# A change to a kernel

A Trainium2 kernel in raw Bass. Each change is traced through the code before it is run; then its result is given, and at the end why.

## The inputs

From the reference program:

~~~python
kernel_name = 'mk_macaron_d1_jaxref_r8_cd50b3'
~~~

The reference program's inputs, by name, type and shape:

~~~text
L0_attn_x: float32 [8, 512, 128]
L0_attn_time_mix_k: float32 [1, 1, 128]
L0_attn_time_mix_v: float32 [1, 1, 128]
L0_attn_time_mix_r: float32 [1, 1, 128]
L0_attn_time_decay: float32 [128]
L0_attn_time_first: float32 [128]
L0_attn_Wk: float32 [128, 128]
L0_attn_Wv: float32 [128, 128]
L0_attn_Wr: float32 [128, 128]
L0_attn_Wo: float32 [128, 128]
L0_ffn_gate_w: float32 [128, 8]
L0_ffn_w1: float32 [8, 128, 512]
L0_ffn_w3: float32 [8, 128, 512]
L0_ffn_w2: float32 [8, 512, 128]
~~~

## The kernel

This version passes the check below. Parts that the changes do not touch are left out, as marked.

~~~python
from collections import Counter, namedtuple
from contextlib import ExitStack
import concourse.bass as bass
from concourse import mybir
ALU = mybir.AluOpType
ACT = mybir.ActivationFunctionType
AX = mybir.AxisListType
F32 = mybir.dt.float32
F16 = mybir.dt.float16
BF16 = mybir.dt.bfloat16
I32 = mybir.dt.int32
U8 = mybir.dt.uint8
P = 128
B, S, D = 8, 512, 128
E, F, TOPK = 8, 512, 2
FC = F // P
JU = S // P
T = 128
FIRST = ((2,), (2,), (2,), (2,))
SECOND = ((2, 2), (2, 1), (1,))
PASSES = FIRST + SECOND
UNITS = tuple(n for units in PASSES for n in units)
R1 = sum(len(units) for units in FIRST)
RUNS = len(UNITS)
PASS = tuple(i for i, units in enumerate(PASSES) for _ in units)
OPEN = tuple(r + 1 < RUNS and PASS[r + 1] == PASS[r] for r in range(RUNS))
MORE = tuple(r > 0 and OPEN[r - 1] for r in range(RUNS))
SET = tuple(i if i < len(FIRST) else i - len(FIRST) for i in PASS)
SETS = max(SET) + 1
U0 = tuple(sum(UNITS[0 if r < R1 else R1:r]) for r in range(RUNS))
UG = max(UNITS)
JG = UG * JU
PASS_STEPS = tuple((sum(units) * S * TOPK + E * (T - 1)) // T for units in PASSES)
FULL = tuple(-((E * (T - 1) - u * S * TOPK) // T) for u in UNITS)
STEPS = tuple(FULL[r] if OPEN[r] else PASS_STEPS[PASS[r]] - MORE[r] * FULL[r - 1] for r in range(RUNS))
SINGLES = E + 1
PAIRS = tuple(0 if OPEN[r] or MORE[r] else (STEPS[r] - SINGLES) // 2 for r in range(RUNS))
NQ = tuple(SINGLES + PAIRS[r] if PAIRS[r] else (STEPS[r] + 1) // 2 for r in range(RUNS))
START = tuple(sum(STEPS[:r]) for r in range(RUNS + 1))
PSTART = tuple(sum(PASS_STEPS[:PASS[r]]) for r in range(RUNS))
PEND = tuple(sum(PASS_STEPS[:PASS[r] + 1]) for r in range(RUNS))
QSTART = tuple(sum(NQ[:r]) for r in range(RUNS + 1))
ROWS = tuple(max(PASS_STEPS[PASS[r]] for r in range(RUNS) if SET[r] == g) * T for g in range(SETS))
TILES = START[RUNS]
assert all(len(units) <= 2 for units in PASSES) and sum(UNITS[:R1]) == sum(UNITS[R1:]) == B
assert all(OPEN[r] or MORE[r] or STEPS[r] == 2 * PAIRS[r] + SINGLES for r in range(RUNS))
UPW, DNW = 4 * F // 2, FC * D
WORDS = UPW + DNW
EPS = 1e-5
WS = 64.0
MAGIC = 0x5F3759DF
NEG = -1e30
BIG = 3e38
STEEP = 60.0
XSLOTS = 3
SLOTS = 6
YSLOTS = 10
RING = 6
SKEW = 3
FILLED_FIRST = 2
FILL = 256
PACE = 64
NORM = ("stats", "rsqrt", "norm", "hi", "lo", "turn", "xnT", "logits", "keep")
MIX = ("combine", "mstats", "mrsqrt", "mnorm", "hi_m", "lo_m", "turn_m", "xT", "pk", "k", "pv", "v", "peak", "pr", "r",
       "gaps", "exps", "sum_a", "sum_b", "weigh", "divide", "divide2", "att", "out", "add")
CHOOSE = ("pick", "pick2", "count", "place", "place2", "scatter", "tiles", "weights")
FINISH = ("combine", "write")
MIX_DONE = MIX.index("att") + 1
NEEDS = {"turn": ("norm",), "pv": ("xT",), "pr": ("xT",), "peak": ("k",), "gaps": ("peak",), "sum_a": ("exps", "v"),
         "sum_b": ("exps",), "divide": ("weigh", "r"), "scatter": ("place2",), "tiles": ("place2",),
         "weights": ("pick2",)}
HOLDS = [("turn", "A", "xnT"), ("turn_m", "A", "xT"), ("pv", "A", "v"), ("out", "A", "add"), ("count", "A", "place2"),
         ("logits", "B", "keep"), ("pk", "B", "k"), ("pr", "B", "r"), ("count", "B", "place"),
         ("xnT", "xnT", "keep"), ("pick", "routing", "weights"), ("peak", "gaps", "exps"), ("exps", "exps", "weigh"),
         ("sum_a", "sums", "att")]
WORK = {"dve": {"combine": 2.6, "stats": 1.3, "mstats": 1.3, "rsqrt": 2.2, "mrsqrt": 2.2, "lo": 0.7, "lo_m": 0.7,
                "peak": 2.0, "gaps": 1.4, "sum_a": 1.9, "sum_b": 1.9, "weigh": 1.4, "divide": 1.6, "divide2": 1.8,
                "att": 1.6, "add": 0.7, "pick": 1.7, "pick2": 1.8, "place": 2.3, "place2": 2.0, "tiles": 0.9,
                "weights": 0.2},
        "act": {"norm": 1.7, "mnorm": 1.7, "hi": 0.6, "hi_m": 0.6, "xnT": 0.6, "keep": 0.2, "xT": 1.0, "k": 0.6,
                "v": 0.6, "r": 0.6, "exps": 4.3},
        "pe": {"turn": 0.45, "logits": 0.9, "turn_m": 0.85, "pk": 1.3, "pv": 1.3, "pr": 1.3, "count": 0.9, "out": 0.9},
        "sp": {"write": 0.0, "scatter": 0.0}}
ENGINE = {step: eng for eng in WORK for step in WORK[eng]}
UP, TURN, DOWN, COPY_T, COPY_Y, SILU, H = 0.67, 0.055, 0.92, 0.3, 0.28, 0.6, 0.69
HOP, LAND, SEND, LOAD = 0.1, 4.0, 1.1, 3.0
SLIP = {"dve": 6.0, "act": 3.6, "pe": 2.0}
SPACE = 1.5
EARLY = -1
LEAD = 2
def tile_of(t):
    run = max(r for r in range(RUNS) if START[r] <= t)
    i = t - START[run]
    if i < 2 * PAIRS[run] or not PAIRS[run]:
        return QSTART[run] + i // 2, i % 2, min(2, STEPS[run] - i + i % 2)
    return QSTART[run] + i - PAIRS[run], 0, 1
TILE_OF = [tile_of(t) for t in range(TILES)]
NE = tuple(STEPS[r] if OPEN[r] or MORE[r] else NQ[r] for r in range(RUNS))
ESTART = tuple(sum(NE[:r]) for r in range(RUNS + 1))
FIRST_STEP = [next(t for t in range(TILES) if TILE_OF[t][0] == q) for q in range(QSTART[RUNS])]
def expert_of(t):
    run = max(r for r in range(RUNS) if START[r] <= t)
    return ESTART[run] + (TILE_OF[t][0] - QSTART[run] if PAIRS[run] else t - START[run])
def paired(t):
    return TILE_OF[t][2] == 2 and PAIRS[max(r for r in range(RUNS) if START[r] <= t)] > 0
def last_step(q):
    return FIRST_STEP[q] + TILE_OF[FIRST_STEP[q]][2] - 1
class Chain:
    def __init__(self, steps, run, unit, due, start, follows=()):
        self.steps, self.run, self.unit, self.due, self.start = steps, run, unit, due, start
        self.follows, self.ends = list(follows), {}
    def next(self):
        return self.steps[len(self.ends)] if len(self.ends) < len(self.steps) else None
    def end(self):
        return self.ends.get(self.steps[-1])
class Clock:
    def __init__(self):
        self.free = dict.fromkeys(("pe", "act", "dve", "sp", "pool"), 0.0)
        self.h, self.y, self.rT, self.turned = {}, {}, {}, {}
        self.rows = {0: 0.0}
        self.turn(0, 0.0)
    def turn(self, q, at):
        run, n = max(r for r in range(RUNS) if QSTART[r] <= q), TILE_OF[FIRST_STEP[q]][2]
        at = max(at, self.rows[run], self.rT.get(q - 1, 0.0))
        at += 2 * n * TURN
        self.free["act"] = self.rT[q] = max(self.free["act"], at + HOP) + n * COPY_T
        return at
    def tile(self, t):
        q, half, _ = TILE_OF[t]
        up1 = max(self.free["pe"], self.rT[q] + HOP, self.h.get(t - 2, 0.0) + HOP) + UP
        if t > SKEW:
            self.free["act"] = self.y[t - SKEW - 1] = max(self.free["act"], self.down + HOP) + COPY_Y
        turned = self.turn(q + 1, up1) if t + 1 < TILES and TILE_OF[t + 1][1] == 0 else up1
        up3 = turned + UP
        silu = max(self.free["act"], up1 + HOP) + SILU
        self.h[t] = self.free["dve"] = max(self.free["dve"], silu + HOP, up3 + HOP) + H
        self.free["act"], self.free["pe"] = silu, up3
        if t >= SKEW:
            self.free["pe"] = self.down = max(up3, self.y.get(t - SKEW - 1, 0.0) + HOP) + DOWN
def make_plan():
    chains, mixed, gathered = [], {}, {}
    def chain(*args):
        chains.append(Chain(*args))
        return chains[-1]
    def route(run, normed):
        chain(CHOOSE, run, 0, (START[run], 0), 0.0, normed)
    never = 1e9
    route(1, [])
    for run in range(2, R1):
        route(run, [chain(NORM, run, b, (START[run], 1), 0.0) for b in range(UNITS[run])])
    for g in range(R1):
        for b in range(UNITS[g]):
            u = U0[g] + b
            need = next(r for r in range(R1, RUNS) if U0[r] <= u < U0[r] + UNITS[r])
            mixed[u] = gathered[g, b] = chain(MIX, g, b, (START[need], 2 + u), never)
        for run in range(R1, RUNS):
            if U0[run] + UNITS[run] in range(U0[g] + 1, U0[g] + UNITS[g] + 1):
                route(run, [chain(NORM, run, b, (START[run], 1), 0.0, [mixed[U0[run] + b]])
                            for b in range(UNITS[run])])
    for run in range(R1, RUNS):
        for b in range(UNITS[run] if PEND[run] < TILES else 0):
            gathered[run, b] = chain(FINISH, run, b, (START[min(run + 2, RUNS - 1)], 3), never)
    plan, first, one = [], range(UNITS[0]), range(UNITS[1])
    def soon(run, *steps):
        plan.extend((EARLY, step, run, b) for step, b in steps)
    soon(0, *(("stats", b) for b in first), ("rsqrt", 0), ("split", 0))
    soon(0, *((step, b) for b in first for step in ("norm", "turn")[:2 - min(b, 1)]))
    soon(0, ("xnT", 0), ("hi", 0), ("lo", 0), ("split", 1))
    for b in first:
        soon(0, *((step, b + 1) for step in ("turn", "hi", "lo") if b + 1 in first), ("logits", b))
        soon(0, *[("split", 2)][:b + 1 not in first], ("keep", b))
        soon(0, *((step, b + 1) for step in ("xnT",) if b + 1 in first))
    soon(0, *((step, 0) for step in CHOOSE))
    soon(1, *(("stats", b) for b in one), ("rsqrt", 0))
    soon(0, *(("split", e) for e in range(3, E)))
    soon(1, *((step, b) for b in one for step in ("norm", "turn", "xnT", "hi", "lo", "logits", "keep")))
    clock, transfers, waiting = Clock(), [], []
    free, held, freed = clock.free, {}, {}
    normed = []
    left = {run: UNITS[run] * JU * TOPK for run in range(1, RUNS)}
    def scale_of(c):
        return next(o for o in chains if o.steps is NORM and (o.run, o.unit) == (c.run, UNITS[c.run] - 1))
    def other_unit_scaled(c, times):
        times.append(scale_of(c).ends.get("rsqrt"))
        return times[-1] is not None
    def ready(c):
        step, ends = c.next(), c.ends
        lane = [other for other in chains[:chains.index(c)] if other.steps is c.steps]
        if step is None or c.start == never or any(len(other.ends) <= len(ends) for other in lane):
            return None
        times = [c.start] + [ends[need] for need in NEEDS.get(step, c.steps[max(len(ends) - 1, 0):len(ends)])
                             if need in ends]
        if not ends:
            times += [other.end() for other in c.follows]
        if step == "xT":
            times += [other.ends.get("att") for other in lane[:-1]]
        if step == "keep":
            times += [other.ends.get("pick2") for other in chains if other.steps is CHOOSE and other.run < c.run]
        if step == "norm" and not other_unit_scaled(c, times):
            return None
# ... lines 201 to 227 left out
    def ask(at, due, name, run, units):
        waiting.append([due, at, name, run, [(b, j, c) for b in units for j in range(JU) for c in range(TOPK)]])
    def send(tile, until):
        while True:
# ... lines 232 to 246 left out
                if name == "gather":
                    gathered[run, transfers[-1][3]].start = free["pool"] + LAND
    def choose(limits):
        best = None
        for c in chains:
            at = ready(c)
            if at is None:
                continue
            step = c.next()
            eng = ENGINE[step]
            start = max(free[eng], at)
            if limits and eng in limits and start + WORK[eng][step] > limits[eng] and not (
                    start <= free[eng] + 0.05 and free[eng] <= limits[eng] - SLIP[eng] + 0.6):
                continue
            late = start - (free[eng] if limits else 0.0)
            key = (late > 0.15 if limits else start - min(c.due[0] > tile + LEAD, 1) * -1.0, c.due, chains.index(c))
            if best is None or key < best[0]:
                best = key, c, at
        return best and best[1:]
    for tile in range(TILES):
        clock.tile(tile)
        for run in range(RUNS):
            if tile == PEND[run] + SKEW:
                for b in range(UNITS[run]):
                    ask(free["pe"] + LAND, tile + (8 if run < R1 else 60) + 4 * MORE[run] + b, "gather", run, [b])
                    plan.append((tile, "gather", run, b))
        send(tile, free["pe"])
        begun = free["pe"]
        limits = {"dve": begun + SLIP["dve"], "act": begun + SLIP["act"], "pe": begun + SLIP["pe"]}
        found = choose(limits)
        while found:
            put(found[0], tile, found[1])
            found = choose(limits)
        while any(tile >= START[run] - LEAD and left[run] for run in left) or (
                tile == TILES - 1 and any(c.next() for c in chains)):
            found, sent = choose(None), len(transfers)
            if found:
                put(found[0], tile, found[1])
            send(tile, 1e8)
            assert found or len(transfers) > sent
    last = [(TILES, step, run, b) for run in range(RUNS) if PEND[run] == TILES
            for step in ("gather", "combine", "write") for b in range(UNITS[run])]
    return plan + last, transfers, clock
PLAN, TRANSFERS, _ = make_plan()
def count(steps, upto):
    order = [p[1:] for p in PLAN if p[1] in steps]
    return order.index(upto) + 1
def run_of(t):
    return max(r for r in range(RUNS) if START[r] <= t)
def wait(eng, sem, value):
    if not isinstance(value, int) or value > 0:
        eng.wait_ge(sem, value)
def in_order(tile, step, before_tiles=None):
    for _, name, run, b in (p for p in PLAN if p[0] == EARLY):
        step(name, run, b)
    if before_tiles:
        before_tiles()
    for t in range(TILES):
        tile(t)
        for _, name, run, b in (p for p in PLAN if p[0] == t):
            step(name, run, b)
def last_steps(step):
    for _, name, run, b in (p for p in PLAN if p[0] == TILES):
        step(name, run, b)
def macaron_kernel(nc, x, channel_vecs, att_w, gate, w1, w3, w2, out):
    with ExitStack() as ctx:
        def sb(name, shape, dt=F32):
            return ctx.enter_context(nc.sbuf_tensor(name, shape, dt))
        def ps(name, shape, dt=F32):
            return ctx.enter_context(nc.psum_tensor(name, shape, dt))
        def sem(name):
            return ctx.enter_context(nc.semaphore(name))
        rows_in = [nc.dram_tensor(f"rows_in{g}", (ROWS[g], 2 * D), F16, kind="Internal").ap() for g in range(SETS)]
        rows_out = [nc.dram_tensor(f"rows_out{g}", (ROWS[g], D), F32, kind="Internal").ap() for g in range(SETS)]
        xres = sb("xres", [P, B * JU, D])
        ffn_w = sb("ffn_w", [P, E, WORDS])
        shared = sb("shared", [P, 2 * E * F])
        gate_w = sb("gate_w", [P, E])
        att_raw = sb("att_raw", [P, 4, D])
        qkv_w = sb("qkv_w", [P, 6, 2, D], F16)
        vecs = sb("vecs", [P, 5])
        omix = sb("omix", [P, 3])
        wdec = sb("wdec", [P, 2])
        ident = sb("ident", [P, P])
        ident16 = sb("ident16", [P, P], F16)
        upper = sb("upper", [P, P], BF16)
        ones16 = sb("ones16", [P, P], BF16)
        zrow = sb("zrow", [P, 2 * D], F16)
        pace = sb("pace", [P, PACE], U8)
        e_desc = sb("e_desc", [P, JG, E])
        t_iota = sb("t_iota", [P, max(PASS_STEPS)])
        stats = sb("stats", [P, JU, 6])
        mv = sb("mv", [P, B, JU, 2])
        var = sb("var", [P, B, JU])
        bits = sb("bits", [P, B, JU], I32)
        rstd = sb("rstd", [P, B, JU])
        shift = sb("shift", [P, B, JU])
        nwt = sb("nwt", [P, B, JU])
        xn = sb("xn", [P, XSLOTS, JU, D])
        parts = sb("parts", [P, B * JU, 2 * D], F16)
        xnT = sb("xnT", [P, S])
        logit = sb("logit", [P, JG, E])
        rt = [sb(f"rt{i}", [P, JG, E]) for i in range(2)]
        picks = sb("picks", [P, TOPK, JG, E])
        placed = sb("placed", [P, TOPK, JG, E])
        mx = [sb(f"mx{i}", [P, JG]) for i in range(2)]
        kx = sb("kx", [P, JG])
        chosen = sb("chosen", [P, JG, E], BF16)
        one_s = sb("one_s", [P, E])
        nei = sb("nei", [P, 2, E], I32)
        neh = sb("neh", [P, 2, E], I32)
        kp = sb("kp", [P, 2, E])
        ends = sb("ends", [P, 3, 1 + E])
        pc = ends[:, 0, :]
        sc = sb("sc", [P, 1 + E])
        ne = sb("ne", [P, 5, E])
        left = sb("left", [P, 2, E])
        tcmp = sb("tcmp", [P, max(NE), 3, E], BF16)
        teid = sb("teid", [P, max(NE)])
        teii = sb("teii", [P, 2, max(NE)], I32)
        slotf = sb("slotf", [P, TOPK, JG])
        slot = sb("slot", [P, 2, B * JU], I32)
        wts = sb("wts", [P, 2, B * JU])
        ed = sb("ed", [P, 2, JG])
        eid = sb("eid", [P, ESTART[RUNS]], I32)
        rin = sb("rin", [P, SLOTS, 2, 2 * D], F16)
        rT = sb("rT", [P, 2, 2, 2 * T], F16)
        sil = sb("sil", [P, 2, FC * T])
        h = sb("h", [P, RING, FC * T])
        yrow = sb("yrow", [P, YSLOTS, D])
        yg = sb("yg", [P, UG, TOPK, JU, D])
        qkv_f = yg[:].rearrange("p b c j d -> p (b c j) d")[:, 0:6, :]
        xT = sb("xT", [P, 2, 2, S + 2], F16)
        kk = sb("kk", [P, 2, S])
        vv = sb("vv", [P, 2, S])
        tr = sb("tr", [P, 2, S])
        stage_w = shared[:].rearrange("p (a k f) -> p a k f", a=2, k=E)
        used = [0]
        def part(cols):
            used[0] += cols
            return shared[:, used[0] - cols:used[0]]
        pp, aa, bb = (part(S + 1) for _ in range(3))
        dd, mn, e1, kv, num, den, tm, att = (part(S) for _ in range(8))
        mxx, e2 = (part(2 * S).rearrange("p (a s) -> p a s", a=2) for _ in range(2))
        pa = [ps(f"pa{q}", [P, FC * T]) for q in range(2)]
        pb = [ps(f"pb{q}", [P, FC * T]) for q in range(2)]
        pT = ps("pT", [P, 2, 2 * T], F16)
        py = ps("py", [P, D])
        bkA = ps("bkA", [P, S])
        bkB = ps("bkB", [P, S])
        s_x = [sem(f"x_in{g}") for g in range(R1)]
        s_gate = sem("gate_in")
        s_vecs = sem("vecs_in")
        s_attw = sem("att_w_in")
        s_stage = [sem(f"stage_in{i}") for i in range(E)]
        s_w2 = sem("w2_in")
        s_zrow = sem("zrow_made")
        s_fill = [sem(f"rows_zeroed{g}") for g in range(SETS)]
        s_rest = [sem(f"more_rows_zeroed{g}") for g in range(SETS)]
        s_const = sem("const_made")
        s_uphi = sem("up_hi_made")
        s_uplo = sem("up_lo_made")
        s_qf = sem("qkv_folded")
        s_qhi = sem("qkv_hi_made")
        s_qlo = sem("qkv_lo_made")
        s_wexp = sem("decay_exp_made")
        s_chain = sem("dve_chain")
        s_rstd = sem("rstd_made")
        s_xn = sem("xn_made")
        s_hi = sem("parts_hi_made")
        s_lo = sem("parts_lo_made")
        s_afull = sem("bankA_full")
        s_aread = sem("bankA_read")
        s_bfull = sem("bankB_full")
        s_bread = sem("bankB_read")
        s_chosen = sem("chosen_made")
        s_ed = sem("gap_exp_made")
        s_slots = sem("slots_made")
        s_eid = sem("tile_experts_made")
        s_pace = sem("transfer_spaced")
        s_scat = [sem(f"scattered{g}") for g in range(SETS)]
        s_rin = [sem(f"tile_in{i}") for i in range(SLOTS)]
        s_turn = sem("tile_turned")
        s_rT = sem("tile_copied")
        s_up1 = sem("w1_up_done")
        s_up3 = sem("w3_up_done")
        s_sil = sem("silu_done")
        s_h = sem("h_made")
        s_y = sem("down_done")
        s_yrow = sem("y_copied")
        s_yst = [sem(f"y_stored{i}") for i in range(YSLOTS)]
        s_gat = [sem(f"gathered{b}") for b in range(UG)]
        s_comb = sem("combined")
        s_min = sem("minmax_made")
        s_exp = sem("exps_made")
        s_sums = sem("sums_made")
        s_att = sem("att_made")
        s_out = sem("out_stored")
        up_w = ffn_w[:, :, 0:UPW].bitcast(F16).rearrange("p e (a f) -> p e a f", a=4)
        block = ctx.enter_context(nc.Block())
        A_STEPS = ("turn", "turn_m", "pv", "out", "count")
        B_STEPS = ("logits", "pk", "pr", "count")
        NORMS = ("norm", "mnorm")
        RSQRTS = ("rsqrt", "mrsqrt")
        SPLITS = {"norm": "hi", "mnorm": "hi_m"}
        def units(run, b):
            u = U0[run] + b
            return u, slice(u * JU, (u + 1) * JU)
        def xn_slot(name, run, b):
            return (count(NORMS, (name, run, b)) - 1) % XSLOTS
        def scattered(run):
            return 16 * TOPK * JU * sum(UNITS[r] for r in range(run + 1) if SET[r] == SET[run])
        def pieces(g, start, end, size):
            return [(g, at, min(at + size, end)) for at in range(start, end, size)]
        fills = [pieces(g, 0, PASS_STEPS[g] * T, ROWS[g] if g < FILLED_FIRST else FILL) for g in range(SETS)]
        rests = [pieces(g, PASS_STEPS[g] * T, ROWS[g], FILL) for g in range(SETS)]
        @block.sync
        def _(sp):
            xv = x.rearrange("b (j p) d -> p (b j) d", p=P)
            ov = out.rearrange("b (j p) d -> p (b j) d", p=P)
            def load_x(g):
                js = slice(U0[g] * JU, (U0[g] + UNITS[g]) * JU)
                sp.dma_start(xres[:, js, :], xv[:, js, :]).then_inc(s_x[g], 16)
            def fill(piece, filled):
                g, start, end = piece
                rows = rows_in[g][start:end, :].rearrange("(r p) c -> p r c", p=P)
                sp.dma_start(rows, zrow[:, None, :].to_broadcast([P, (end - start) // P, 2 * D])).then_inc(filled[g], 16)
            def stage(e):
                for n, a in enumerate((w1, w3)):
                    sp.dma_start(stage_w[:, n, e, :], a[e, :, :]).then_inc(s_stage[e], 16)
            load_x(0)
            sp.dma_start(gate_w[:], gate).then_inc(s_gate, 16)
            sp.dma_start(vecs[:], channel_vecs).then_inc(s_vecs, 16)
            stage(0)
            stage(1)
            load_x(1)
            for e in range(2, E):
                stage(e)
            sp.wait_ge(s_zrow, 1)
            for piece in fills[0]:
                fill(piece, s_fill)
            sp.dma_start(att_raw[:], att_w).then_inc(s_attw, 16)
            for e in range(E):
                sp.dma_start(ffn_w[:, e, UPW:WORDS].rearrange("p (c d) -> p c d", d=D),
                             w2[e, :, :].rearrange("(c p) d -> p c d", p=P)).then_inc(s_w2, 16)
            for g in range(2, R1):
                load_x(g)
            for piece in fills[1]:
                fill(piece, s_fill)
            later = [(piece, s_fill) for g in range(2, SETS) for piece in fills[g]]
            later += [(piece, s_rest) for g in range(SETS) for piece in rests[g]]
            def load(q):
                t = FIRST_STEP[q]
                run, n = run_of(t), TILE_OF[t][2]
                if t == START[run]:
                    sp.wait_ge(s_scat[SET[run]], scattered(run))
                wait(sp, s_turn, q - SLOTS + 1)
                at = (t - PSTART[run]) * T
                sp.dma_start(rin[:, q % SLOTS, 0:n, :],
                             rows_in[SET[run]][at:at + n * T, :].rearrange("(n p) c -> p n c", p=P)
                             ).then_inc(s_rin[q % SLOTS], 16)
            def step(name, run, b):
                if name == "write":
                    u, js = units(run, b)
                    sp.wait_ge(s_comb, count(("combine",), ("combine", run, b)))
                    sp.dma_start(ov[:, js, :], xres[:, js, :]).then_inc(s_out, 16)
            for q in range(SLOTS):
                load(q)
            for t in range(TILES + SKEW + 1):
                if t < TILES and TILE_OF[t][1] == 0 and TILE_OF[t][0] + SLOTS < QSTART[RUNS]:
                    load(TILE_OF[t][0] + SLOTS)
                if t > SKEW:
                    sp.wait_ge(s_yrow, t - SKEW)
                if t < len(later):
                    fill(*later[t])
                for _, name, run, b in (p for p in PLAN if p[0] == t < TILES):
                    step(name, run, b)
            last_steps(step)
            sp.wait_ge(s_out, 16 * B)
        @block.gpsimd
        def _(pool):
            pool.memset(ident[:], 0.0).then_inc(s_const, 1)
            pool.memset(upper[:], 0.0).then_inc(s_const, 1)
            pool.wait_ge(s_const, 2)
            pool.affine_select(out=ident[:], in_=ident[:], compare_op=ALU.not_equal, fill=1.0, base=0,
                               pattern=[[-1, P]], channel_multiplier=1).then_inc(s_const, 1)
            pool.affine_select(out=upper[:], in_=upper[:], compare_op=ALU.is_ge, fill=1.0, base=0,
                               pattern=[[-1, P]], channel_multiplier=1).then_inc(s_const, 1)
            pool.wait_ge(s_const, 4)
            pool.tensor_copy(ident16[:], ident[:]).then_inc(s_const, 1)
            pool.iota(e_desc[:], [[0, JG], [-1, E]], E, 0, allow_small_or_imprecise_dtypes=True).then_inc(s_const, 1)
            pool.iota(t_iota[:], [[1, max(PASS_STEPS)]], 0, 0, allow_small_or_imprecise_dtypes=True).then_inc(s_const, 1)
            def scatter(run, b, j, c):
                g = SET[run]
                at = (U0[run] + b) * JU + j
                if (b, j, c) == (0, 0, 0):
                    pool.wait_ge(s_slots, run + 1)
                    pool.wait_ge(s_lo, max(count(("lo", "lo_m"), ("lo", run, i)) for i in range(UNITS[run])))
                    pool.wait_ge(s_fill[g], 16 * len(fills[g]))
                    if run >= R1 and rests[g]:
                        pool.wait_ge(s_rest[g], 16 * len(rests[g]))
                pool.indirect_dma_start(
                    rows_in[g][:], bass.IndirectOffsetOnAxis(ap=slot[:, c, at:at + 1], axis=0),
                    parts[:, at, :], None).then_inc(s_scat[g], 16)
            def gather(run, b, j, c):
                at = (U0[run] + b) * JU + j
                if (b, j, c) == (0, 0, 0):
                    for k in range(YSLOTS):
                        pool.wait_ge(s_yst[k], 16 * len(range(k, PEND[run], YSLOTS)))
                if (j, c) == (0, 0):
                    before = [p[1:] for p in PLAN if p[1] == "gather" and p[3] == b]
                    at_b = before.index(("gather", run, b))
                    if at_b:
                        pool.wait_ge(s_comb, count(("combine",), ("combine", before[at_b - 1][1], b)))
                pool.indirect_dma_start(
                    yg[:, b, c, j, :], None, rows_out[SET[run]][0:PASS_STEPS[PASS[run]] * T, :],
                    bass.IndirectOffsetOnAxis(ap=slot[:, c, at:at + 1], axis=0)).then_inc(s_gat[b], 16)
            def every(run, units):
                return [(run, b, j, c) for b in units for j in range(JU) for c in range(TOPK)]
            for one in every(0, range(UNITS[0])):
                scatter(*one)
            for sent, (gate, name, *one) in enumerate(TRANSFERS):
                wait(pool, s_h, gate)
                wait(pool, s_pace, sent)
                if name == "scatter":
                    scatter(*one)
                else:
                    gather(*one)
                pool.memset(pace[:], 0).then_inc(s_pace, 1)
            for run in range(RUNS):
                for one in every(run, range(UNITS[run] if PEND[run] == TILES else 0)):
                    gather(*one)
        @block.scalar
        def _(act):
            act.wait_ge(s_vecs, 16)
            act.activation(wdec[:, 0:1], vecs[:, 3:4], ACT.Exp).then_inc(s_wexp, 1)
            def split(e):
                act.wait_ge(s_stage[e], 32)
                act.activation(up_w[:, e, 0::2, :], stage_w[:, :, e, :], ACT.Copy, scale=WS).then_inc(s_uphi, 1)
            def split_mix():
                act.wait_ge(s_qf, 1)
                act.activation(qkv_w[:, :, 0, :], qkv_f, ACT.Copy, scale=WS).then_inc(s_qhi, 1)
            def copy_T(q):
                n = TILE_OF[FIRST_STEP[q]][2] * T
                act.wait_ge(s_turn, q + 1)
                if q >= 2:
                    act.wait_ge(s_up3, last_step(q - 2) + 1)
                act.activation(rT[:, q % 2, :, 0:n], pT[:, :, 0:n], ACT.Copy).then_inc(s_rT, 1)
            def copy_y(t):
                act.wait_ge(s_y, t + 1)
                wait(act, s_yst[t % YSLOTS], 16 * (t // YSLOTS))
                act.activation(yrow[:, t % YSLOTS, :], py[:], ACT.Copy).then_inc(s_yrow, 1)
            def store(t):
                run = run_of(t)
                at = (t - PSTART[run]) * T
                act.wait_ge(s_yrow, t + 1)
                act.dma_start(rows_out[SET[run]][at:at + T, :], yrow[:, t % YSLOTS, :]
                             ).then_inc(s_yst[t % YSLOTS], 16)
            def tile(t):
                if t > SKEW:
                    copy_y(t - SKEW - 1)
                if t + 1 < TILES and TILE_OF[t + 1][1] == 0:
                    copy_T(TILE_OF[t + 1][0])
                act.wait_ge(s_up1, t + 1)
                act.activation(sil[:, t % 2, :], pa[t % 2][:], ACT.Silu, scale=1.0 / WS).then_inc(s_sil, 1)
                if t > SKEW:
                    store(t - SKEW - 1)
            def normalise(name, run, b):
                u, js = units(run, b)
                i, at = count(NORMS, (name, run, b)), xn_slot(name, run, b)
                scale = "mrsqrt" if name == "mnorm" else "rsqrt"
                scaled = b if name == "mnorm" else 0 if run < 2 else UNITS[run] - 1
                act.wait_ge(s_rstd, count(RSQRTS, (scale, run, scaled)))
                if i > XSLOTS:
                    order = [p[1:] for p in PLAN if p[1] in NORMS]
                    old, orun, ob = order[i - XSLOTS - 1]
                    act.wait_ge(s_lo, count(("lo", "lo_m"), ("lo" if old == "norm" else "lo_m", orun, ob)))
                    if old == "norm":
                        act.wait_ge(s_afull, count(A_STEPS, ("turn", orun, ob)))
                for j in range(JU):
                    ins = act.activation(xn[:, at, j, :], xres[:, js, :][:, j, :], ACT.Identity,
                                         bias=shift[:, u, j:j + 1], scale=rstd[:, u, j:j + 1])
                ins.then_inc(s_xn, 1)
            def step(name, run, b):
                u, js = units(run, b)
                me = (name, run, b)
                if name == "split":
                    split(b)
                if name in NORMS:
                    normalise(name, run, b)
                if name in ("hi", "hi_m"):
                    src = ("norm" if name == "hi" else "mnorm", run, b)
                    act.wait_ge(s_xn, count(NORMS, src))
                    act.activation(parts[:, js, 0:D], xn[:, xn_slot(*src), :, :], ACT.Copy).then_inc(s_hi, 1)
                if name == "xnT":
                    act.wait_ge(s_afull, count(A_STEPS, ("turn", run, b)))
                    wait(act, s_bfull, count(("xnT",), me) and last_logits(run, b))
                    act.activation(xnT[:], bkA[:], ACT.Copy).then_inc(s_aread, 1)
                if name == "keep":
                    act.wait_ge(s_bfull, count(B_STEPS, ("logits", run, b)))
                    wait(act, s_chosen, run)
                    act.activation(logit[:, b * JU:(b + 1) * JU, :],
                                   bkB[:, 0:JU * E].rearrange("p (j e) -> p j e", e=E), ACT.Copy).then_inc(s_bread, 1)
                if name == "count":
                    act.wait_ge(s_chosen, run + 1)
                    jg = JU * UNITS[run]
                    act.activation(ed[:, 0, 0:jg], ed[:, 1, 0:jg], ACT.Tanh, scale=0.5).then_inc(s_ed, 1)
                if name == "xT":
                    act.wait_ge(s_afull, count(A_STEPS, ("turn_m", run, b)))
                    act.activation(xT[:, u % 2, :, 2:S + 2], bkA[:].bitcast(F16).rearrange("p (h s) -> p h s", h=2),
                                   ACT.Copy).then_inc(s_aread, 1)
                if name == "k":
                    act.wait_ge(s_bfull, count(B_STEPS, ("pk", run, b)))
                    wait(act, s_att, count(("att",), ("att", run, b)) - 2)
                    act.activation(kk[:, u % 2, :], bkB[:], ACT.Copy, scale=1.0 / WS).then_inc(s_bread, 1)
                if name == "v":
                    act.wait_ge(s_afull, count(A_STEPS, ("pv", run, b)))
                    act.activation(vv[:, u % 2, :], bkA[:], ACT.Copy, scale=0.5 / WS).then_inc(s_aread, 1)
                if name == "r":
                    act.wait_ge(s_bfull, count(B_STEPS, ("pr", run, b)))
                    act.activation(tr[:, u % 2, :], bkB[:], ACT.Tanh, scale=0.5 / WS).then_inc(s_bread, 1)
                if name == "exps":
                    act.wait_ge(s_min, count(("gaps",), ("gaps", run, b)))
                    wait(act, s_sums, count(("weigh",), ("weigh", run, b)) - 1)
                    act.activation(e1, mn, ACT.Exp)
                    act.activation(e2[:], mxx[:], ACT.Exp, scale=-1.0).then_inc(s_exp, 1)
            def last_logits(run, b):
                i = count(("logits",), ("logits", run, b))
                order = [p[1:] for p in PLAN if p[1] == "logits"]
                return count(B_STEPS, order[i - 2]) if i >= 2 else 0
            def before_tiles():
                copy_T(0)
                split_mix()
            in_order(tile, step, before_tiles=before_tiles)
            for t in range(TILES - SKEW - 1, TILES):
                copy_y(t)
                store(t)
        @block.vector
        def _(dve):
            chained = [0]
            def link(ins):
                chained[0] += 1
                ins.then_inc(s_chain, 1)
                dve.wait_ge(s_chain, chained[0])
            dve.memset(zrow[:], 0.0).then_inc(s_zrow, 1)
            dve.memset(ones16[:], 1.0)
            dve.memset(one_s[:], 1.0)
            dve.memset(pc[:, 0:1], 0.0)
            dve.memset(sc[:, 0:1], 0.0)
            dve.memset(eid[:], 0)
            link(dve.memset(xT[:, :, :, 0:2], 0.0))
            def statistics(run, b):
                u, js = units(run, b)
                for j in range(JU):
                    ins = dve.bn_stats(stats[:, j, :], xres[:, js, :][:, j, :])
                link(ins)
                for j in range(JU):
                    ins = dve.bn_aggr(mv[:, u, j, :], stats[:, j, :])
                link(ins)
            def rsqrt(bs):
                v, r, w = var[:, bs, :], rstd[:, bs, :], nwt[:, bs, :]
                third = 8.0 / 3.0
                link(dve.tensor_scalar(v, mv[:, bs, :, 1], EPS, third * third, ALU.add, ALU.mult))
                link(dve.tensor_scalar(bits[:, bs, :], v.bitcast(I32), 1, None, ALU.logical_shift_right))
                link(dve.tensor_scalar(r.bitcast(I32), bits[:, bs, :], -1.0, float(MAGIC), ALU.mult, ALU.add))
                link(dve.tensor_tensor(w, r, r, ALU.mult))
                link(dve.tensor_tensor(w, w, v, ALU.mult))
                link(dve.scalar_tensor_tensor(w, w, -10.0 / 3.0, w, ALU.add, ALU.mult))
                link(dve.scalar_tensor_tensor(r, w, 5.0, r, ALU.add, ALU.mult))
                link(dve.tensor_tensor(w, r, r, ALU.mult))
                link(dve.scalar_tensor_tensor(w, w, -0.5 / (third * third), v, ALU.mult, ALU.mult))
                link(dve.scalar_tensor_tensor(r, w, 1.5, r, ALU.add, ALU.mult))
                dve.scalar_tensor_tensor(shift[:, bs, :], mv[:, bs, :, 0], -1.0, r, ALU.mult,
                                         ALU.mult).then_inc(s_rstd, 1)
            def parts_lo(name, run, b):
                u, js = units(run, b)
                src = ("norm" if name == "lo" else "mnorm", run, b)
                dve.wait_ge(s_xn, count(NORMS, src))
                dve.wait_ge(s_hi, count(("hi", "hi_m"), (SPLITS[src[0]], run, b)))
                dve.tensor_tensor(parts[:, js, D:2 * D], xn[:, xn_slot(*src), :, :], parts[:, js, 0:D],
                                  ALU.subtract).then_inc(s_lo, 1)
            def pick_expert(run, c):
                jg = JU * UNITS[run]
                lg, masked, first, picked = logit[:, 0:jg, :], rt[0][:, 0:jg, :], rt[1][:, 0:jg, :], picks[:, c, 0:jg, :]
                def per_token(v):
                    return v[:, 0:jg, None].to_broadcast([P, jg, E])
# ... lines 733 to 799 left out
            def place2(run):
# ... lines 801 to 803 left out
                def each(i):
                    return ne[:, i, None, :].to_broadcast([P, jg, E])
# ... lines 806 to 811 left out
                link(dve.tensor_tensor(at, at, inside, ALU.add))
                link(dve.tensor_tensor(both, picks[:, :, 0:jg, :], at[:, None, :, :].to_broadcast([P, TOPK, jg, E]),
                                       ALU.mult))
                link(dve.tensor_reduce(slotf[:, :, 0:jg], both, AX.X, ALU.add))
                dve.tensor_copy(slot[:, :, js], slotf[:, :, 0:jg]).then_inc(s_slots, 1)
            def at_tiles(first, n, k):
                return t_iota[:, first:first + n, None, None].to_broadcast([P, n, k, E])
            def starts(i, n, k):
                return ends[:, None, i:i + k, 1:].to_broadcast([P, n, k, E])
# ... lines 821 to 839 left out
            def expert_weights(run):
                jg = JU * UNITS[run]
                js = slice(U0[run] * JU, U0[run] * JU + jg)
                dve.wait_ge(s_ed, run + 1)
                half = 0.25 / WS
                dve.tensor_scalar(wts[:, 0, js], ed[:, 0, 0:jg], -half, half, ALU.mult, ALU.add)
                dve.tensor_scalar(wts[:, 1, js], ed[:, 0, 0:jg], half, half, ALU.mult, ALU.add)
            def split(e):
                dve.wait_ge(s_uphi, e + 1)
                dve.scalar_tensor_tensor(up_w[:, e, 1::2, :], stage_w[:, :, e, :], WS, up_w[:, e, 0::2, :],
                                         ALU.mult, ALU.subtract).then_inc(s_uplo, 1)
# ... lines 851 to 865 left out
            def split_mix():
                dve.wait_ge(s_qf, 1)
                dve.wait_ge(s_qhi, 1)
                dve.scalar_tensor_tensor(qkv_w[:, :, 1, :], qkv_f, WS, qkv_w[:, :, 0, :],
                                         ALU.mult, ALU.subtract).then_inc(s_qlo, 1)
            def tile(t):
                dve.wait_ge(s_sil, t + 1)
                dve.wait_ge(s_up3, t + 1)
                if t >= RING:
                    dve.wait_ge(s_y, last_step(TILE_OF[t - RING][0]) + 1)
                dve.tensor_tensor(h[:, t % RING, :], sil[:, t % 2, :], pb[t % 2][:], ALU.mult).then_inc(s_h, 1)
            def combine(run, b):
                u, js = units(run, b)
                runs = [p[2] for p in PLAN if p[1] == "gather" and p[3] == b]
                dve.wait_ge(s_gat[b], 16 * TOPK * JU * (runs.index(run) + 1))
                for c in range(TOPK):
                    for j in range(JU):
                        xj = xres[:, js, :][:, j, :]
# ... lines 884 to 953 left out
            def tile_and_mix(t):
                tile(t)
                if t == 1:
                    split_mix()
# ... lines 958 to 960 left out
        def _(pe):
            pe.wait_ge(s_const, 7)
            weight_bytes = ffn_w[:].rearrange("p e w -> p (e w)").bitcast(U8)
            def turn_tile(q):
                pe.wait_ge(s_rin[q % SLOTS], 16 * (q // SLOTS + 1))
                wait(pe, s_rT, q)
                for n in range(TILE_OF[FIRST_STEP[q]][2]):
                    for part in range(2):
                        mm = pe.transpose(pT[:, part, n * T:(n + 1) * T],
                                          rin[:, q % SLOTS, n, part * D:(part + 1) * D], ident16[:])
                mm.then_inc(s_turn, 1)
            def up(t, bank, w):
                q, half, _ = TILE_OF[t]
                per, own = (FC // 2, slice(0, 2 * T)) if paired(t) else (FC, slice(half * T, (half + 1) * T))
                cols = own.stop - own.start
                for i in range(per):
                    c = half * per % FC + i
                    for k, (wp, xp) in enumerate(((0, 0), (0, 1), (1, 0))):
                        at = 2 * ((w + wp) * F + c * P)
                        mm = pe.matmul(bank[:, i * cols:(i + 1) * cols],
                                       weight_bytes[:, bass.ds(experts[expert_of(t)] * 4 + at, 2 * P)].bitcast(F16),
                                       rT[:, q % 2, xp, own], start=(k == 0), stop=(k == 2))
                return mm
            def down(t):
                q, block, _ = TILE_OF[t]
                cols, per = (2 * T, FC // 2) if paired(t) else (T, FC)
                wait(pe, s_yrow, t)
                for c in range(FC):
                    w = weight_bytes[:, bass.ds(experts[expert_of(t)] * 4 + 4 * (UPW + c * D), 4 * D)].bitcast(F32)
                    at = c % per * cols + (block * T if paired(t) else 0)
                    step = FIRST_STEP[q] + c // per if paired(t) else t
                    mm = pe.matmul(py[:], h[:, step % RING, at:at + T], w, start=(c == 0), stop=(c == FC - 1))
                mm.then_inc(s_y, 1)
            experts = {}
            def load_experts(run):
                pe.wait_ge(s_eid, run + 1)
                _, found = nc.values_load_multi_w_load_instructions(
                    eid[0:1, ESTART[run]:ESTART[run + 1]], engines=(mybir.EngineType.PE,), min_val=0,
                    max_val=(E - 1) * WORDS,
                    skip_runtime_bounds_check_because="tiles() writes a count of experts, at most E - 1, times WORDS")
                for k in range(NE[run]):
                    experts[ESTART[run] + k] = found[k]
# ... lines 1003 to 1015 left out
            def bank_free(s_read, uses):
                wait(pe, s_read, uses - 1)
            def project(u, i, bank):
                n = 0
                for f, start in ((i, 2), (3 + i, 1)):
                    for wp, xp in ((0, 0), (0, 1), (1, 0)):
                        mm = pe.matmul(bank[:], qkv_w[:, f, wp, :], xT[:, u % 2, xp, start:start + S],
                                       start=(n == 0), stop=(n == 5))
                        n += 1
                return mm
            def step(name, run, b):
# ... lines 1027 to 1057 left out
                if name == "turn_m":
                    pe.wait_ge(s_lo, count(("lo", "lo_m"), ("lo_m", run, b)))
                    a16 = bkA[:].bitcast(F16)
                    for part in range(2):
                        for j in range(JU):
                            mm = pe.transpose(a16[:, part * S + j * P:part * S + (j + 1) * P],
                                              parts[:, u * JU + j, part * D:(part + 1) * D], ident16[:])
                    mm.then_inc(s_afull, 1)
                if name == "pk":
# ... lines 1067 to 1079 left out
            def weights_in():
                turn_tile(0)
                pe.wait_ge(s_uplo, E)
                pe.wait_ge(s_w2, 16 * E)
# ... lines 1084 to 1087 left out
def kernel(L0_attn_x, L0_attn_time_mix_k, L0_attn_time_mix_v, L0_attn_time_mix_r, L0_attn_time_decay,
# ... lines 1089 to 1105 left out
    args = [nc.dram_tensor(f"in_{n}", a.shape, mybir.dt.from_np(a.dtype), kind="ExternalInput").ap()
            for n, a in arrays.items()]
    out = nc.dram_tensor("out_0", (B, S, D), F32, kind="ExternalOutput").ap()
# ... lines 1109 to 1112 left out
~~~

## The check

Each version is built for the chip and then run in the instruction-level simulator with its race detector on. The run must end, and the outputs must be finite and agree with the reference within bounds. A version can fail by a data race, a semaphore race, a deadlock, NaN or inf, wrong values, a read of memory that it has not written, or a refusal by the build. The simulator fills memory that was never written with NaN and refuses most reads of bytes that still belong to an earlier tile.

## Change 1, to the kernel above

~~~diff
--- before.py
+++ after.py
@@ -16,8 +16,8 @@
 FC = F // P
 JU = S // P
 T = 128
-FIRST = ((2,), (2,), (2,), (2,))
-SECOND = ((2, 2), (2, 1), (1,))
+FIRST = ((2, 2), (2, 2))
+SECOND = ((2, 2), (2, 2))
 PASSES = FIRST + SECOND
 UNITS = tuple(n for units in PASSES for n in units)
 R1 = sum(len(units) for units in FIRST)
~~~

### Trace

1. One hunk: `FIRST` becomes `((2, 2), (2, 2))` and `SECOND` becomes `((2, 2), (2, 2))`. All derived tables move: `RUNS`, `SET`, `STEPS`, `NQ`, `NE`, `ROWS`. With them move the plan, `rows_in`/`rows_out`, `s_scat`, `s_fill`, `s_rest` and `eid`.

2. Tables. `UNITS` is eight 2s, `R1`=4, `RUNS`=8, `PASS`=(0,0,1,1,2,2,3,3). `OPEN` holds on even runs, `MORE` on odd. `SET`=(0,0,1,1,0,0,1,1), `SETS`=2 (was 4). `PASS_STEPS`=(4096+1016)//128=39. `FULL`=9, so `STEPS` alternates 9, 30 and `START`=0,9,39,48,78,87,117,126,156. `PAIRS` is all 0; `NQ` alternates 5, 15. Both asserts hold: the unit sums are 8, and each run is open or more. The old kernel already had a (2, 2) pass with 9 and 30 steps.

3. Space. `UG`, `JG`, `max(PASS_STEPS)`=39 and `max(NE)`=30 are unchanged. `eid` goes from 146 to 156 int32 columns, 40 bytes. Set semaphores become fewer. SBUF growth is negligible.

4. Fills. `ROWS`=4992 for both sets, so `fills[g]` is one piece of 39 tiles and `rests[g]` is empty. `later` is empty. The scatter waits `16 * len(fills[g])`=16, and `if run >= R1 and rests[g]` skips. Every row is zeroed before scattering.

5. Does the prefetch deadlock? `for q in range(SLOTS): load(q)` reaches q=5, whose first tile is 9=`START[1]`, so SP waits `s_scat[0]`>=16*8*4=512 before its tile loop. Loads 0..4 cover tiles 0..8 and were issued. The planner forces run 1's scatters at tile 7 (`tile >= START[run] - LEAD and left[run]`), and h(7) needs only loads up to q4. PE turns q5 inside tile 8. The gate written by `send` is left out; a tile-7 gate leaves no cycle. Nothing on SP after that wait feeds run 1's scatter. Later boundaries repeat this: q=40 is requested at tile 66, its scatters due by 76.

6. Can run 1's increments meet run 0's wait on `s_scat[0]`>=256? Run 1's CHOOSE is a chain, planned at tile 0 or later, so DVE emits its `place2` after h(0). h(0) needs load(0), which follows that wait. Pool's `pool.wait_ge(s_slots, run + 1)` closes it.

7. The same question for runs 2 and 3, both set 1. SP waits 256 at load(20), reached at tile 27. DVE has about 1.7 us spare a tile, so run 3's routing could be ready before then; the pace and the `s_h` gate hold its scatters. Whether `ready`, `put` or `send` holds a `MORE` run's scatter until the open run has started is left out. The old runs 4/5 and 6/7 shared sets and waits in this form, and run 5 could also be routed well before run 4's tiles. The printed lines show no violation, though this place stays the most exposed.

8. Row reuse. Run 4 scatters into `rows_in[0]` after the gathers, which wait `s_yst` for 39 stores, so every load of passes 0's tiles is finished. Run 4 stores into `rows_out[0]` from tile 78, while run 1's gathers (units 2 and 3) read it from tile 42. Run 4 needs only units 0 and 1, so the data chain does not cover those gathers. They come due at 54 and 55; about 32 transfers at 1.5 us take some 20 tiles. Their `combine` likely becomes ready in the tile 60s and fills DVE gaps. A `combine` planned before tile 78 waits `s_gat[b]`, and h(78), down and the store come after it on DVE.

9. `yg` reuse: gathers of runs 0 and 1 are both asked at tile 42. Run 1's gather waits `s_comb` for `("combine", 0, b)`, in plan order. That is ordered.

10. Tail. `PEND`=156 for runs 6 and 7. `last` lists gather, combine, write for 6, then 7; Pool gathers in that order, each waiting on the earlier combine. FINISH covers runs 4 and 5. Eight writes give `s_out`=128=16*B.

11. Early plan: `UNITS[0]`=`UNITS[1]`=2 and `R1`=4 as before; `need` finds a run for every u, and each `route` fires once. PE loads at most 30 experts for a run, as before.

12. Forecast: a pass. The riskiest access is run 4's store into `rows_out[0]` against run 1's gathers, closed by `dve.wait_ge(s_gat[b], ...)` ahead of h(78). Next is a semaphore race on `s_scat[1]`, which only left-out planner lines could settle.

Verdict before the run: it passes the check (chance of passing: 60 in 100).

### Result

The version failed with a semaphore race.

~~~text
SemaphoreRace: SP (I-146) waits for semaphore $143 scattered1 >= 256, which can be met by Pool (I-592) (incremented it to 16), Pool (I-598) (incremented it to 32), Pool (I-604) (incremented it to 48), Pool (I-610) (incremented it to 64), Pool (I-616) (incremented it to 80), Pool (I-622) (incremented it to 96), Pool (I-628) (incremented it to 112), Pool (I-634) (incremented it to 128), Pool (I-640) (incremented it to 144), Pool (I-646) (incremented it to 160), Pool (I-652) (incremented it to 176), Pool (I-658) (incremented it to 192), Pool (I-664) (incremented it to 208), Pool (I-670) (incremented it to 224), Pool (I-676) (incremented it to 240), Pool (I-682) (incremented it to 256) and also by Pool (I-652) (incremented it to 176), Pool (I-658) (incremented it to 192), Pool (I-664) (incremented it to 208), Pool (I-670) (incremented it to 224), Pool (I-676) (incremented it to 240), Pool (I
~~~

## Trying a fix

The message is about the SP wait for `scattered1` >= 256. Sixteen Pool increments, I-592 to I-682, raise it to 256: two units times `JU`=4 times `TOPK`=2 is run 2's count. A second list starts at I-652 and is cut; it likely goes on with run 3's increments. Change 1 makes `SET[2]` and `SET[3]` both 1, so the runs share `s_scat[1]`. Run 3's scatters wait only for a planned `s_h` gate, `s_pace`, its slots and parts; step 7 left open whether these follow run 2's wait. A transfer's completion is not ordered by Pool's issue order. A repair can place each `MORE` run's scatters after the previous run's SP wait. The turn of run 2's first load, `QSTART[2]`=20, supplies that. One guard in `scatter` covers runs 1, 3, 5 and 7.

~~~diff
--- before.py
+++ after.py
@@ -542,4 +542,6 @@
                 if (b, j, c) == (0, 0, 0):
                     pool.wait_ge(s_slots, run + 1)
+                    if MORE[run]:
+                        pool.wait_ge(s_turn, QSTART[run - 1] + 1)
                     pool.wait_ge(s_lo, max(count(("lo", "lo_m"), ("lo", run, i)) for i in range(UNITS[run])))
                     pool.wait_ge(s_fill[g], 16 * len(fills[g]))
~~~

PE turns load 20 only after SP has passed the 256 wait and issued that load, so run 3's increments come after the wait. No cycle shows: turning it needs run 2's scatters, earlier on Pool, while run 3 is first needed at load 25. Gathers already need stores of the whole pass before. No semaphore or byte is added. The remaining risk is a data race between a `MORE` run's scatters and the open run's later loads, or step 8's reuse of rows. Chance of passing: 70 in 100.

The patched version passed the check.

The run confirms that the guard removes the race and that no other fault shows; it was not run on a chip. The guard cures the fault with more order than needed: run 3's scatters need only follow SP's wait, or the increments that it counts, while the guard also holds them until load 20 has landed and been turned. "wait only for" is false: `pool.wait_ge(s_fill[g], 16 * len(fills[g]))` also holds them. "earlier on Pool" rests on left-out planner lines.

## Why change 1 failed

A wait for a count is safe from an uncounted increment that is ordered after the wait, or after the increments it counted. `s_pace` spaces issue and gives neither, and the race shows that the `s_h` gates of run 3's scatters, which left-out lines choose, did not give it either. Before the change, runs 2 and 3 were in different sets and so used separate semaphores. The Trainium skill's DMA page says a wait on a shared semaphore can pass before the earlier DMA lands, so a chip could load unlanded rows (not run).

The trace in hindsight. Step 7 went wrong. It met the right pair at `load(20)`, said that run 3's routing could be ready before then, and still closed with "The printed lines show no violation". Step 6 had closed runs 0 and 1 with a real chain through `s_slots`. No such chain was found for run 3, and that absence was the finding. Step 12 then left the point to planner lines.

The comparison with old runs 4/5 and 6/7 was also unsound. In the passing kernel run 2 shared its semaphore with run 8, the last run, and not with run 3. The old sharing runs 5 and 7 are routed with `[mixed[U0[run] + b]]`, so they follow a mix. The loop `for run in range(2, R1):` gives run 3 no such predecessor. That mixing is what likely held the old sharing runs back; the planner's final order is not printed.

The patched version supplies the missing chain through `s_turn`, and its run showed no second fault.

To carry over. When a regrouping puts two runs' DMAs on one semaphore, find for each earlier wait the printed chain that puts the later run's increments after that wait, or after the increments it counts. Spacing the issues is not such a chain. Without one, add a wait that supplies it or give each run its own semaphore.
